# A change to a kernel

A Trainium2 kernel in Tile for eight cores. Each change is traced through the code before it is run; then its result is given, and at the end why.

## The inputs

From the reference program:

~~~python
kernel_name = 'mk_xattn_ffn_d1_seqx_r4_017173'
~~~

The reference program's inputs, by name, type and shape, before any split over the cores:

~~~text
x: bfloat16 [16, 256, 256]
ctx_1024: bfloat16 [16, 256, 256]
L0_xattn_Wi: bfloat16 [256, 256]
L0_xattn_bi: bfloat16 [256]
L0_xattn_Wg: bfloat16 [256, 256]
L0_xattn_bg: bfloat16 [256]
L0_xattn_A: bfloat16 [256, 256]
L0_xattn_Bm: bfloat16 [256, 256]
L0_xattn_Wo: bfloat16 [256, 256]
L0_xattn_bo: bfloat16 [256]
L0_xattn_decay: bfloat16 [1, 16, 1]
L0_ffn_w_gate: bfloat16 [1024, 256]
L0_ffn_w_up: bfloat16 [1024, 256]
L0_ffn_w_down: bfloat16 [256, 1024]
~~~

## The kernel

This version passes the check below.

~~~python
from concourse import bass, mybir
from concourse.masks import make_identity
F32 = mybir.dt.float32
BF16 = mybir.dt.bfloat16
I32 = mybir.dt.int32
ACT = mybir.ActivationFunctionType
ALU = mybir.AluOpType
AX = mybir.AxisListType
L = 4
K = 256 // L
NB = 2
NT = NB * K
PAD = 2
SWEEPS = 3
TOL = 2.0 ** -7
MAGIC = 1.5 * 2.0 ** 23
TMAGIC = 192.0
D = 256
INNER = 1024
GROUPS = [list(range(8))]
def input_shard_spec():
    ax = ("core_a", "core_b", "hbm")
    return {"x": (ax, None, None), "ctx_1024": (ax, None, None)}
def kernel(tc, ins, outs):
    nc = tc.nc
    v, s, g, t, sy = nc.vector, nc.scalar, nc.gpsimd, nc.tensor, nc.sync
    out = outs[0]
    with tc.sbuf_pool(name="const", bufs=1) as cp, tc.sbuf_pool(name="work", bufs=3) as wp, \
            tc.psum_pool(name="ps", bufs=2) as pp, tc.psum_pool(name="po", bufs=1) as pp1:
        def ps(tag, dtype=F32, n=512):
            pool = pp if tag in "TGU" else pp1
            return pool.tile([128, n], dtype, name="p" + tag, tag=tag)
        def col(n, nm, dt=F32):
            return cp.tile([128, n], dt, name=nm)
        def load(eng, nm, src, shape):
            z = cp.tile(shape, BF16, name=nm)
            eng.dma_start(out=z[:], in_=src)
            return z
        def row(eng, nm):
            return load(eng, "r" + nm, ins["L0_xattn_" + nm].rearrange("(o d) -> o d", o=1), [1, D])
        def mat(eng, nm):
            return load(eng, "n" + nm, ins["L0_xattn_" + nm].rearrange("(c p) i -> p c i", p=128), [128, 2, D])
        small = {}
        ctx = load(sy, "ctx", ins["ctx_1024"].rearrange("b (k j) d -> (b k) j d", j=L), [128, L, D])
        xt = load(s, "xt", ins["x"].rearrange("b (k j) d -> (b k) j d", j=L), [128, L, D])
        dec_row = load(sy, "dec_row", ins["L0_xattn_decay"].rearrange("a h c -> a (h c)"), [1, 16])
        small["Wi"] = mat(sy, "Wi")
        bi_row = row(sy, "bi")
        small["Wg"] = mat(sy, "Wg")
        bg_row = row(sy, "bg")
        small["Bm"] = mat(sy, "Bm")
        small["A"] = mat(sy, "A")
        wgate = load(sy, "wgate", ins["L0_ffn_w_gate"].rearrange("(c p) i -> p c i", p=128), [128, 8, D])
        wup = load(sy, "wup", ins["L0_ffn_w_up"].rearrange("(c p) i -> p c i", p=128), [128, 8, D])
        small["Wo"] = mat(sy, "Wo")
        bo_row = row(sy, "bo")
        wdown = load(sy, "wdown", ins["L0_ffn_w_down"].rearrange("(c p) i -> p c i", p=128), [128, 2, INNER])
        idb = col(128, "idb", BF16)
        make_identity(nc, idb[:])
        dummy = col(1, "dummy")
        v.memset(dummy[:], 0.0)
        s.activation(dummy[:], dummy[:], ACT.Silu)
        onesb = col(128, "onesb", BF16)
        v.memset(onesb[:], 1.0)
        ones_row = cp.tile([1, 256], BF16, name="ones_row")
        v.memset(ones_row[:], 1.0)
        onesf = col(1, "onesf")
        v.memset(onesf[:], 1.0)
        neghalf = col(L, "neghalf")
        v.memset(neghalf[:], -0.5)
        magicb = col(1, "magicb")
        v.memset(magicb[:], MAGIC)
        dec = col(2, "dec")
        dec_rep = cp.tile([1, D], BF16, name="dec_rep")
        idf = col(128, "idf")
        onesff = col(128, "onesff")
        kv = cp.tile([128, 2, NB, 256], F32, name="kv")
        rr = cp.tile([128, 2, NB, 256], F32, name="rr")
        st6 = cp.tile([128, L, 6], F32, name="st6")
        mv = cp.tile([128, L, 2], F32, name="mv")
        rs, nmr = col(L, "rs"), col(L, "nmr")
        bghalf = col(2, "bghalf")
        wT = {}
        wmean, wscl = col(3, "wmean"), col(3, "wscl")
        wguT = [cp.tile([128, 2, INNER], BF16, name="wguT%d" % i) for i in range(2)]
        wdT = cp.tile([128, 8, D], BF16, name="wdT")
        big = [(w, w[:].rearrange("p c i -> p (c i)")) for w in (wgate, wup, wdown)]
        xh = cp.tile([128, L, D], F32, name="xh")
        rrj = rr[:].rearrange("p h b (k j) -> p h j (b k)", j=L)
        GJ = 2
        NG = GJ * NT
        gate = [[cp.tile([128, GJ, 2, K], BF16, name="gate%d%d" % (q, b)) for b in range(NB)] for q in range(L // GJ)]
        cc = [[cp.tile([128, GJ, 2, K], BF16, name="cc%d%d" % (q, b)) for b in range(NB)] for q in range(L // GJ)]
        st = [[cp.tile([128, 2, K], BF16, name="st%d%d" % (j, b)) for b in range(NB)] for j in range(L - 1)]
        se = [[cp.tile([128, 2, PAD + K], BF16, name="se%d%d" % (j, b)) for b in range(NB)] for j in range(2)]
        def ctx_T(hf):
            cps = ps("T", BF16, 512)
            cps3 = cps[:].rearrange("p (j n) -> p j n", j=L)
            for j in range(L):
                t.transpose(cps3[:, j, :], ctx[:, j, hf * 128:(hf + 1) * 128], idb[:])
            s.activation(kv[:, hf].rearrange("p b (k j) -> p (b k) j", j=L),
                         cps3.rearrange("p j n -> p n j"), ACT.Square)
        def stats(q):
            h = slice(2 * q, 2 * q + 2)
            for i in range(2 * q, 2 * q + 2):
                v.bn_stats(st6[:, i, :], xt[:, i, :])
                v.bn_aggr(mv[:, i, :], st6[:, i, :])
            ve = col(2, "ve%d" % q)
            g.tensor_scalar(ve[:], mv[:, h, 1], 1e-5, None, op0=ALU.add)
            g.tensor_tensor(rs[:, h], ve[:], neghalf[:, 0:2], op=ALU.pow)
        def neg_mean(q):
            h = slice(2 * q, 2 * q + 2)
            v.scalar_tensor_tensor(nmr[:, h], mv[:, h, 0], -1.0, rs[:, h], op0=ALU.mult, op1=ALU.mult)
        def scan(hf):
            for b in range(NB):
                v.tensor_tensor_scan(rr[:, hf, b, :], dec[:, hf:hf + 1].to_broadcast([128, 256]), kv[:, hf, b, :], 0.0,
                                     op0=ALU.mult, op1=ALU.add)
        def small_T(nm):
            p = ps("T", BF16, 512)
            p3 = p[:].rearrange("p (i o) -> p i o", i=2)
            for oc in range(2):
                for ic in range(2):
                    t.transpose(p3[:, ic, oc * 128:(oc + 1) * 128], small[nm][:, oc, ic * 128:(ic + 1) * 128], idb[:])
            d = cp.tile([128, 2, D], BF16, name="t" + nm)
            s.copy(d[:], p3)
            wT[nm] = d
        def neg_half_A():
            d2 = cp.tile([128, 2, D], BF16, name="tAh")
            g.tensor_scalar(d2[:], wT["A"][:], -0.5, 0.0, op0=ALU.mult, op1=ALU.add)
            wT["Ah"] = d2
        wabs = [cp.tile([128, 2048], BF16, name="wabs%d" % i) for i in range(3)]
        wpart = col(3, "wpart")
        def prep_abs(i, q):
            sl = slice(q * 1024, (q + 1) * 1024)
            v.tensor_scalar(wabs[i][:, sl].bitcast(mybir.dt.uint16), big[i][1][:, sl].bitcast(mybir.dt.uint16), 0x7FFF,
                            None, op0=ALU.bitwise_and)
        def prep_sum(i):
            pw = ps("T")
            for q in range(16):
                t.matmul(pw[:, 0:1], wabs[i][:, q * 128:(q + 1) * 128], onesb[:, 0:1], start=(q == 0), stop=(q == 15))
            v.tensor_copy(wpart[:, i:i + 1], pw[:, 0:1])
        def prep_mean(i):
            pw = ps("T")
            t.matmul(pw[:, 0:1], onesff[:], wpart[:, i:i + 1], start=True, stop=True)
            v.tensor_scalar(wmean[:, i:i + 1], pw[:, 0:1], 1.0 / (D * INNER), 1e-5, op0=ALU.mult, op1=ALU.max)
            v.reciprocal(wscl[:, i:i + 1], wmean[:, i:i + 1])
        def prep_scale(i, q):
            sl = slice(q * 1024, (q + 1) * 1024)
            wf = big[i][1]
            g.tensor_scalar(wf[:, sl], wf[:, sl], wscl[:, i:i + 1], TMAGIC, op0=ALU.mult, op1=ALU.add)
        def prep_clip(i, q):
            sl = slice(q * 1024, (q + 1) * 1024)
            wf = big[i][1]
            v.tensor_scalar(wf[:, sl], wf[:, sl], TMAGIC - 1.0, TMAGIC + 1.0, op0=ALU.max, op1=ALU.min)
        def prep_T(i, q):
            w = big[i][0]
            p = ps("T", BF16, 512)
            if i < 2:
                oh, ic = q // 2, q % 2
                for c in range(4):
                    t.transpose(p[:, c * 128:(c + 1) * 128], w[:, oh * 4 + c, ic * 128:(ic + 1) * 128], idb[:])
                d = wguT[i][:, ic, oh * 512:(oh + 1) * 512]
            else:
                for c in range(2):
                    for oc in range(2):
                        t.transpose(p[:, c * 256 + oc * 128:c * 256 + (oc + 1) * 128],
                                    w[:, oc, (q * 2 + c) * 128:(q * 2 + c + 1) * 128], idb[:])
                d = wdT[:, q * 2:(q + 1) * 2, :].rearrange("p c o -> p (c o)")
            s.activation(d[:, 0:256], p[:, 0:256], ACT.Copy, bias=-TMAGIC)
            v.tensor_scalar(d[:, 256:512], p[:, 256:512], -TMAGIC, None, op0=ALU.add)
        def high(z):
            return z[:].rearrange("p h n -> p (h n)").bitcast(BF16).rearrange("p (h n e) -> p h n e", h=2, e=2)[:, :, :, 1]
        def group(q):
            def gt(nm, dt):
                return cp.tile([128, 2, NG], dt, name="%s%d" % (nm, q))
            def mm(p, w, part, start, stop):
                for m in range(2):
                    for k in range(2):
                        t.matmul(p[:, m * NG:(m + 1) * NG], wT[w][:, k, m * 128:(m + 1) * 128], part[:, k, :],
                                 start=start and m == 0 and k == 0, stop=stop and m == 1 and k == 1,
                                 skip_group_check=True)
            neg_mean(q)
            for j in range(q * GJ, (q + 1) * GJ):
                s.activation(xh[:, j, :], xt[:, j, :], ACT.Identity, bias=nmr[:, j:j + 1], scale=rs[:, j:j + 1])
            p = ps("G")
            p4 = p[:].rearrange("p (h j n) -> p h j n", h=2, j=GJ)
            for j in range(GJ):
                for hf in range(2):
                    t.transpose(p4[:, hf, j, :], xh[:, q * GJ + j, hf * 128:(hf + 1) * 128], idf[:])
            pi = ps("U")
            for m in range(2):
                t.matmul(pi[:, m * NG:(m + 1) * NG], bi_row[:, m * 128:(m + 1) * 128], ones_row[:, :NG],
                         start=(m == 0), stop=False, skip_group_check=True)
            yield
            ret, retl = gt("ret", F32), gt("retl", BF16)
            for hf in range(2):
                v.tensor_tensor(ret[:, hf].rearrange("p (j n) -> p j n", j=GJ), p4[:, hf],
                                rrj[:, hf, q * GJ:(q + 1) * GJ, :], op=ALU.mult)
            mm(pi, "Wi", high(ret), False, False)
            yield
            v.tensor_tensor(retl[:], ret[:], high(ret), op=ALU.subtract)
            mm(pi, "Wi", retl, False, True)
            inp, inpl = gt("inp", F32), gt("inpl", BF16)
            s.copy(inp[:], pi[:].rearrange("p (h n) -> p h n", h=2))
            yield
            ph = ps("G")
            mm(ph, "Wg", high(inp), True, False)
            pc = ps("OP"[q])
            mm(pc, "Bm", high(inp), True, False)
            v.tensor_tensor(inpl[:], inp[:], high(inp), op=ALU.subtract)
            mm(ph, "Wg", inpl, False, True)
            yield
            mm(pc, "Bm", inpl, False, False)
            th, uu, ul = gt("th", F32), gt("uu", F32), gt("ul", BF16)
            for m in range(2):
                s.activation(th[:, m], ph[:, m * NG:(m + 1) * NG], ACT.Tanh, bias=bghalf[:, m:m + 1], scale=0.5)
            v.scalar_tensor_tensor(uu[:], th[:], 1.0, inp[:], op0=ALU.subtract, op1=ALU.mult)
            mm(pc, "Ah", high(uu), False, False)
            yield
            v.tensor_tensor(ul[:], uu[:], high(uu), op=ALU.subtract)
            mm(pc, "Ah", ul, False, True)
            for b in range(NB):
                g.tensor_scalar(gate[q][b][:].rearrange("p j h k -> p h j k"),
                                th[:].rearrange("p h (j b k) -> p h j b k", j=GJ, b=NB)[:, :, :, b, :],
                                0.5, 0.5, op0=ALU.mult, op1=ALU.add)
            for b in range(NB):
                s.copy(cc[q][b][:].rearrange("p j h k -> p h j k"),
                       pc[:].rearrange("p (h j b k) -> p h j b k", h=2, j=GJ, b=NB)[:, :, :, b, :])
            yield
        ordered = {mybir.EngineType.PE, mybir.EngineType.DVE, mybir.EngineType.Activation, mybir.EngineType.Pool}
        with tc.manual_schedule(engines=ordered):
            pwarm = ps("G")
            for _ in range(22):
                t.matmul(pwarm[:, 0:128], onesb[:], onesb[:], start=True, stop=True)
            v.tensor_copy(idf[:], idb[:])
            v.memset(onesff[:], 1.0)
            ctx_T(0)
            ctx_T(1)
            stats(0)
            v.tensor_copy(dec_rep[:].rearrange("o (h r) -> o h r", h=16),
                          dec_row[:].unsqueeze(2).to_broadcast([1, 16, 16]))
            pdc = ps("O")
            for m in range(2):
                t.matmul(pdc[:, m:m + 1], dec_rep[:, m * 128:(m + 1) * 128], ones_row[:, 0:1], start=True, stop=True)
            stats(1)
            v.tensor_copy(dec[:], pdc[:, 0:2])
            scan(0)
            small_T("Wi")
            g0, g1 = group(0), group(1)
            next(g0)
            small_T("Wg")
            pb = ps("P")
            for m in range(2):
                t.matmul(pb[:, m:m + 1], bg_row[:, m * 128:(m + 1) * 128], ones_row[:, 0:1], start=True, stop=True)
            scan(1)
            next(g1)
            next(g0)
            small_T("Bm")
            prep_abs(0, 0)
            next(g1)
            small_T("A")
            neg_half_A()
            next(g0)
            next(g1)
            v.tensor_scalar(bghalf[:], pb[:, 0:2], 0.5, None, op0=ALU.mult)
            prep_abs(0, 1)
            next(g0)
            prep_sum(0)
            next(g1)
            prep_mean(0)
            prep_abs(1, 0)
            next(g0)
            prep_scale(0, 0)
            prep_abs(1, 1)
            next(g1)
            prep_sum(1)
            prep_mean(1)
            next(g0)
            prep_abs(2, 0)
            next(g1)
            prep_scale(0, 1)
        small_T("Wo")
        prep_clip(0, 0)
        prep_abs(2, 1)
        prep_sum(2)
        prep_mean(2)
        for z in se:
            for b in range(NB):
                g.memset(z[b][:, :, 0:PAD], 0.0)
        def step(b, j, prev, dst, first):
            p = ps("GU"[b], F32, 2 * K)
            p3 = p[:].rearrange("p (h k) -> p h k", h=2)
            t.matmul(p[:], idb[:], cc[j // GJ][b][:, j % GJ].rearrange("p h k -> p (h k)"), start=True, stop=first,
                     skip_group_check=True)
            if not first:
                x = wp.tile([128, 2, K], BF16, name="gs%d" % b)
                v.tensor_tensor(x[:], gate[j // GJ][b][:, j % GJ], prev, op=ALU.mult)
                for k in range(2):
                    for m in range(2):
                        t.matmul(p3[:, m, :], wT["A"][:, k, m * 128:(m + 1) * 128], x[:, k, :], start=False,
                                 stop=(k == 1 and m == 1), skip_group_check=True)
            s.activation(dst, p3, ACT.Tanh)
        def sweep(src, dst, first=False, between=None):
            for j in range(L):
                for b in range(NB):
                    prev = src[b][:, :, PAD - 1:PAD - 1 + K] if j == 0 else st[j - 1][b][:]
                    step(b, j, prev, dst[b][:, :, PAD:] if j == L - 1 else st[j][b][:], first and j == 0)
                if between:
                    between()
        def chain(*fs):
            return lambda: [f() for f in fs]
        def P(f, *a):
            return lambda: f(*a)
        pieces = [chain(P(prep_T, 0, 0), P(prep_clip, 0, 1), P(prep_scale, 1, 0)),
                  chain(P(prep_T, 0, 1), P(prep_scale, 1, 1)),
                  chain(P(prep_T, 0, 2), P(prep_clip, 1, 0)),
                  chain(P(prep_T, 0, 3), P(prep_scale, 2, 0)),
                  chain(P(prep_T, 1, 0), P(prep_clip, 1, 1), P(prep_scale, 2, 1)),
                  P(prep_T, 1, 1),
                  chain(P(prep_T, 1, 2), P(prep_clip, 2, 0)),
                  chain(P(prep_T, 1, 3), P(prep_clip, 2, 1)),
                  P(prep_T, 2, 0), P(prep_T, 2, 1), P(prep_T, 2, 2), P(prep_T, 2, 3)]
        def piece():
            if pieces:
                pieces.pop(0)()
        for m in range(SWEEPS):
            sweep(se[(m + 1) % 2], se[m % 2], m == 0, piece)
        last = se[(SWEEPS - 1) % 2]
        old = se[SWEEPS % 2]
        dd = cp.tile([128, NB, 2, K], F32, name="dd")
        for b in range(NB):
            v.tensor_tensor(dd[:, b], last[b][:, :, PAD:], old[b][:, :, PAD:], op=ALU.subtract)
        dmx, bad = col(1, "dmx"), col(1, "bad")
        v.tensor_reduce(dmx[:], dd[:].rearrange("p b h n -> p (b h n)"), axis=AX.X, op=ALU.max,
                        apply_absolute_value=True)
        v.tensor_scalar(bad[:], dmx[:], TOL, None, op0=ALU.is_gt)
        pf = ps("P")
        t.matmul(pf[0:1, 0:1], bad[:], onesf[:], start=True, stop=True)
        flag = cp.tile([1, 1], I32, name="flag")
        v.tensor_copy(flag[:], pf[0:1, 0:1])
        every = [cp.tile([128, 8, D], BF16, name="every%d" % j) for j in range(L)]
        mine = [cp.tile([128, D], BF16, name="mine%d" % j) for j in range(L)]
        keep = [{nm: cp.tile([128] + shape, dt, name="%s_%d" % (nm, j)) for nm, shape, dt in
                 (("x2", [D], F32), ("xqT", [2, 128], BF16), ("ag", [2], F32))} for j in range(L)]
        ov = out.rearrange("(r b) (k j) d -> (b k) r j d", r=8, j=L)
        def wt(shape, dt, nm):
            return wp.tile([128] + shape, dt, name=nm)
        def head(j):
            kp = keep[j]
            po = ps("O", F32, D)
            t.matmul(po[:], ones_row[:, 0:128], bo_row[:], start=True, stop=False, skip_group_check=True)
            t.matmul(po[:], idb[:], xt[:, j, :], start=False, stop=False, skip_group_check=True)
            for k in range(2):
                for b in range(NB):
                    sj = last[b][:, k, PAD:] if j == L - 1 else st[j][b][:, k, :]
                    t.matmul(po[b * K:(b + 1) * K, :], sj, wT["Wo"][:, k, :], start=False, stop=(k == 1),
                             skip_group_check=True)
            f6, fm = wt([6], F32, "f6"), wt([2], F32, "fm")
            v.bn_stats(f6[:], po[:])
            v.bn_aggr(fm[:], f6[:])
            s.copy(kp["x2"][:], po[:])
            fv, fr = wt([1], F32, "fv"), wt([1], F32, "fr")
            g.tensor_scalar(fv[:], fm[:, 1:2], 1e-5, None, op0=ALU.add)
            g.tensor_tensor(fr[:], fv[:], neghalf[:, 0:1], op=ALU.pow)
            xc, am = wt([D], F32, "xc"), wt([1], F32, "am")
            v.tensor_scalar(xc[:], po[:], fm[:, 0:1], None, op0=ALU.subtract)
            v.tensor_reduce(am[:], xc[:], axis=AX.X, op=ALU.max, apply_absolute_value=True)
            t1, sc = wt([1], F32, "t1"), wt([1], F32, "sc")
            v.tensor_scalar(t1[:], am[:], fr[:], 1e-5, op0=ALU.mult, op1=ALU.max)
            v.reciprocal(sc[:], t1[:])
            v.tensor_scalar(sc[:], sc[:], fr[:], 127.0, op0=ALU.mult, op1=ALU.mult)
            v.tensor_scalar(xc[:], xc[:], sc[:], MAGIC, op0=ALU.mult, op1=ALU.add)
            xq = wt([D], BF16, "xq")
            v.tensor_scalar(xq[:], xc[:], MAGIC + 127.0, MAGIC, op0=ALU.min, op1=ALU.subtract)
            g.tensor_scalar(kp["ag"][:], wmean[:, 0:2], t1[:], 1.0 / 127.0, op0=ALU.mult, op1=ALU.mult)
            pt = ps("T", BF16, 256)
            for k in range(2):
                t.transpose(pt[:, k * 128:(k + 1) * 128], xq[:, k * 128:(k + 1) * 128], idb[:])
            v.tensor_scalar(kp["xqT"][:].rearrange("p k n -> p (k n)"), pt[:], -128.0, None, op0=ALU.max)
        hid = [{} for _ in range(L)]
        def mid(j):
            kp = keep[j]
            sg, hh, hm = wt([INNER], F32, "sg"), wt([INNER], F32, "hh"), wt([2], F32, "hm")
            hid[j].update(hh=hh, hm=hm)
            for q in range(2):
                sl = slice(q * 512, (q + 1) * 512)
                pg, pu = ps("G"), ps("U")
                for k in range(2):
                    t.matmul(pg[:], kp["xqT"][:, k, :], wguT[0][:, k, sl], start=(k == 0), stop=(k == 1))
                for k in range(2):
                    t.matmul(pu[:], kp["xqT"][:, k, :], wguT[1][:, k, sl], start=(k == 0), stop=(k == 1))
                s.activation(sg[:, sl], pg[:], ACT.Silu, scale=kp["ag"][:, 0:1])
                v.tensor_tensor(hh[:, sl], sg[:, sl], pu[:], op=ALU.mult)
                v.tensor_reduce(hm[:, q:q + 1], hh[:, sl], axis=AX.X, op=ALU.max, apply_absolute_value=True)
        def tail(j):
            kp = keep[j]
            hh, hm = hid[j]["hh"], hid[j]["hm"]
            t2, hs, hd = wt([1], F32, "t2"), wt([1], F32, "hs"), wt([1], F32, "hd")
            v.tensor_tensor(t2[:], hm[:, 0:1], hm[:, 1:2], op=ALU.max)
            v.tensor_scalar(t2[:], t2[:], kp["ag"][:, 1:2], 1e-5, op0=ALU.mult, op1=ALU.max)
            v.reciprocal(hs[:], t2[:])
            v.tensor_scalar(hs[:], hs[:], kp["ag"][:, 1:2], 127.0, op0=ALU.mult, op1=ALU.mult)
            g.tensor_scalar(hd[:], t2[:], wmean[:, 2:3], 1.0 / 127.0, op0=ALU.mult, op1=ALU.mult)
            hq, hqT = wt([INNER], BF16, "hq"), wt([8, 128], BF16, "hqT")
            pd = ps("P", F32, D)
            for q in range(2):
                sl = slice(q * 512, (q + 1) * 512)
                s.activation(hh[:, sl], hh[:, sl], ACT.Identity, bias=magicb[:], scale=hs[:])
                g.tensor_scalar(hq[:, sl], hh[:, sl], 1.0, -MAGIC, op0=ALU.mult, op1=ALU.add)
                pq = ps("T", BF16, 512)
                for c in range(4):
                    t.transpose(pq[:, c * 128:(c + 1) * 128], hq[:, (q * 4 + c) * 128:(q * 4 + c + 1) * 128], idb[:])
                v.tensor_scalar(hqT[:, q * 4:(q + 1) * 4, :].rearrange("p c n -> p (c n)"), pq[:], 127.0, -128.0,
                                op0=ALU.min, op1=ALU.max)
                for c in range(q * 4, (q + 1) * 4):
                    t.matmul(pd[:], hqT[:, c, :], wdT[:, c, :], start=(c == 0), stop=(c == 7))
            v.scalar_tensor_tensor(mine[j][:], pd[:], hd[:], kp["x2"][:], op0=ALU.mult, op1=ALU.add)
        head(0)
        while pieces:
            piece()
        head(1)
        rv = nc.values_load(flag[0:1, 0:1], min_val=0, max_val=128)
        with tc.If(rv > 0):
            with tc.For_i(0, K, 1):
                sweep(last, last)
            head(0)
            head(1)
        with tc.collective(replica_groups=GROUPS, shared_outs=[e[:] for e in every], sems=L) as c:
            def send(j):
                inc = c.remote_dma_broadcast_einops(every[j][:], mine[j][:], remote_sem=c.sems[j],
                                                    repeat="R p f -> S p R f")
                c.wait_inc(c.sems[j], inc, acquire=[every[j][:]])
                (sy, s)[j % 2].dma_start(out=ov[:, :, j, :], in_=every[j][:])
            for j in range(L):
                mid(j)
                tail(j)
                send(j)
                if j + 2 < L:
                    head(j + 2)
~~~

## The check

Each version is built for the chip and then run in the instruction-level simulator with its race detector on. The run must end, and the outputs must be finite and agree with the reference within bounds. A version can fail by a data race, a semaphore race, a deadlock, NaN or inf, wrong values, a read of memory that it has not written, or a refusal by the build. The simulator fills memory that was never written with NaN and refuses most reads of bytes that still belong to an earlier tile. Tile gives a tile its slot at its first write; tiles of one tag take their slots in the order in which the code first writes them, while other ready work may be reordered; a deadlock over slots is found when the kernel is built.

## Change 1, to the kernel above

~~~diff
--- before.py
+++ after.py
@@ -21,15 +21,176 @@
 def input_shard_spec():
     ax = ("core_a", "core_b", "hbm")
     return {"x": (ax, None, None), "ctx_1024": (ax, None, None)}
+PE, DVE, ACTE, POOL, SP = "pe", "dve", "act", "pool", "sp"
+ENGINES = {mybir.EngineType.PE, mybir.EngineType.DVE, mybir.EngineType.Activation, mybir.EngineType.Pool}
+SAME = {PE: 0.0, DVE: 0.13, ACTE: 0.15, POOL: 0.12, SP: 0.0}
+CROSS = 0.17
+def _size(ap):
+    d = str(ap.dtype)
+    return 4 if "32" in d else 2 if "16" in d else 1
+def _region(ap):
+    pstride, pn = ap.ap[0]
+    pstride = max(pstride, 1)
+    p0, off = divmod(ap.offset, pstride)
+    if pn == 1 and len(ap.ap) > 1:
+        ext = sum((n - 1) * abs(st) for st, n in ap.ap[1:]) + 1
+    else:
+        ext = sum((n - 1) * abs(st) for st, n in ap.ap[1:]) + 1
+    z = _size(ap)
+    return ap.tensor.name, p0, p0 + pn, off * z, (off + ext) * z
+def _free(ap):
+    n = 1
+    for _, c in ap.ap[1:]:
+        n *= c
+    return n
+def _overlap(a, b):
+    return a[0] == b[0] and a[1] < b[2] and b[1] < a[2] and a[3] < b[4] and b[3] < a[4]
+class Plan:
+    def __init__(self, psum):
+        self.psum = psum
+        self.nodes = []
+        self.writes, self.reads = {}, {}
+        self.arrive = {}
+    def add(self, eng, dur, issue, reads, writes, boost=0.0):
+        i = len(self.nodes)
+        pred, start = {}, 0.0
+        def dep(j):
+            lat = SAME[eng] if self.nodes[j][0] == eng else CROSS
+            pred[j] = max(pred.get(j, 0.0), lat)
+        rr = [_region(a) for a in reads]
+        ww = [_region(a) for a in writes]
+        for r in rr:
+            start = max(start, self.arrive.get(r[0], 0.0))
+            for w, j in self.writes.get(r[0], ()):
+                if _overlap(r, w):
+                    dep(j)
+        for r in ww:
+            start = max(start, self.arrive.get(r[0], 0.0))
+            bank = eng == PE and r[0] in self.psum
+            for w, j in self.writes.get(r[0], ()):
+                if _overlap(r, w) or bank and self.nodes[j][0] == PE:
+                    dep(j)
+            for w, j in self.reads.get(r[0], ()):
+                if _overlap(r, w):
+                    dep(j)
+        for r in ww:
+            self.writes[r[0]] = [(w, j) for w, j in self.writes.get(r[0], ())
+                                 if not (r[1] <= w[1] and w[2] <= r[2] and r[3] <= w[3] and w[4] <= r[4])
+                                 or (eng == PE and r[0] in self.psum)][-24:]
+            self.reads[r[0]] = [(w, j) for w, j in self.reads.get(r[0], ())
+                                if not (r[1] <= w[1] and w[2] <= r[2] and r[3] <= w[3] and w[4] <= r[4])]
+            self.writes[r[0]].append((r, i))
+        for r in rr:
+            self.reads.setdefault(r[0], []).append((r, i))
+        self.nodes.append((eng, dur, issue, pred, start, boost))
+    def issue(self):
+        n = len(self.nodes)
+        succ = [[] for _ in range(n)]
+        for i, nd in enumerate(self.nodes):
+            for j, lat in nd[3].items():
+                succ[j].append((i, lat))
+        rank = [0.0] * n
+        for i in range(n - 1, -1, -1):
+            nd = self.nodes[i]
+            rank[i] = nd[1] + nd[5] + max([lat + rank[k] for k, lat in succ[i]], default=0.0)
+        left = [len(nd[3]) for nd in self.nodes]
+        ready = [nd[4] for nd in self.nodes]
+        avail = {e: [] for e in SAME}
+        for i in range(n):
+            if left[i] == 0:
+                avail[self.nodes[i][0]].append(i)
+        free = dict.fromkeys(SAME, 0.0)
+        order = []
+        while len(order) < n:
+            best = None
+            for e, c in avail.items():
+                if not c:
+                    continue
+                first = max(free[e], min(ready[i] for i in c))
+                pick = max((i for i in c if ready[i] <= first + 0.03), key=lambda i: (rank[i], -i))
+                at = max(first, ready[pick])
+                if best is None or at < best[0]:
+                    best = (at, e, pick)
+            at, e, i = best
+            avail[e].remove(i)
+            end = at + self.nodes[i][1]
+            free[e] = end
+            order.append(i)
+            for k, lat in succ[i]:
+                ready[k] = max(ready[k], end + lat)
+                left[k] -= 1
+                if left[k] == 0:
+                    avail[self.nodes[k][0]].append(k)
+        for i in order:
+            self.nodes[i][2]()
+def _cost(eng, op, out, ins, ptr):
+    n = _free(out)
+    f32 = any(_size(a) == 4 for a in ins + [out])
+    if eng == PE:
+        return 0.02 + n * 0.00048 * (2 if _size(ins[0]) == 4 and n > 1 else 1)
+    if eng == ACTE:
+        return 0.055 + n * 0.00083 + 0.045 * ptr
+    if eng == POOL:
+        if op == "tensor_tensor":
+            return 0.35 + 0.155 * n
+        return 0.15 + n * (0.00095 if n > 16 else 0.01)
+    if op == "tensor_reduce" or op == "bn_stats":
+        return 0.067 + _free(ins[0]) * 0.00105
+    if op == "tensor_tensor_scan":
+        return 0.067 + n * 0.00201
+    if op in ("tensor_scalar", "tensor_copy"):
+        r = 0.00104 / 4 if not f32 else 0.00104 / 2
+        return 0.067 + n * r + 0.06 * ptr
+    if op == "tensor_tensor" and not f32:
+        return 0.067 + n * 0.00052
+    return 0.067 + n * 0.00105
+class Rec:
+    def __init__(self, box, eng, name):
+        self.box, self.eng, self.name = box, eng, name
+    def __getattr__(self, op):
+        f = getattr(self.eng, op)
+        def call(*args, **kw):
+            plan = self.box[0]
+            if plan is None:
+                return f(*args, **kw)
+            aps = [a for a in list(args) + list(kw.values()) if hasattr(a, "tensor") and hasattr(a, "ap")]
+            out = kw.get("out", args[0] if args else None)
+            writes = [out] + ([kw["accum_out"]] if kw.get("accum_out") is not None else [])
+            reads = [a for a in aps if not any(a is w for w in writes)]
+            ptr = sum(1 for a in reads if _free(a) == 1 and _free(out) > 4)
+            plan.add(self.name, _cost(self.name, op, out, reads or [out], ptr), lambda: f(*args, **kw), reads, writes)
+        return call
 def kernel(tc, ins, outs):
     nc = tc.nc
-    v, s, g, t, sy = nc.vector, nc.scalar, nc.gpsimd, nc.tensor, nc.sync
+    box = [None]
+    v, s, g, t = (Rec(box, e, n) for e, n in ((nc.vector, DVE), (nc.scalar, ACTE), (nc.gpsimd, POOL), (nc.tensor, PE)))
+    sy = nc.sync
     out = outs[0]
-    with tc.sbuf_pool(name="const", bufs=1) as cp, tc.sbuf_pool(name="work", bufs=3) as wp, \
-            tc.psum_pool(name="ps", bufs=2) as pp, tc.psum_pool(name="po", bufs=1) as pp1:
+    with tc.sbuf_pool(name="const", bufs=1) as cp, tc.psum_pool(name="ps", bufs=1) as pp:
+        banks = [pp.tile([128, 512], F32, name="bank%d" % i, tag="bank%d" % i) for i in range(8)]
+        psum = {z[:].tensor.name for z in banks}
+        rings = {"T": [0, 1], "G": [2, 3], "U": [4, 5], "O": [6], "P": [7]}
         def ps(tag, dtype=F32, n=512):
-            pool = pp if tag in "TGU" else pp1
-            return pool.tile([128, n], dtype, name="p" + tag, tag=tag)
+            r = rings[tag]
+            r.append(r.pop(0))
+            z = banks[r[-1]][:]
+            return (z if dtype == F32 else z.bitcast(dtype))[:, 0:n]
+        slots = {}
+        def wt(shape, dt, nm, bufs=2):
+            ring = slots.setdefault(nm, [])
+            if len(ring) < bufs:
+                z = cp.tile([128] + shape, dt, name="%s_%d" % (nm, len(ring)))
+                ring.append(z)
+                return z
+            ring.append(ring.pop(0))
+            return ring[-1]
+        def start_plan(arrive={}):
+            box[0] = Plan(psum)
+            box[0].arrive = arrive
+        def end_plan():
+            plan, box[0] = box[0], None
+            with tc.manual_schedule(engines=ENGINES):
+                plan.issue()
         def col(n, nm, dt=F32):
             return cp.tile([128, n], dt, name=nm)
         def load(eng, nm, src, shape):
@@ -42,7 +203,7 @@
             return load(eng, "n" + nm, ins["L0_xattn_" + nm].rearrange("(c p) i -> p c i", p=128), [128, 2, D])
         small = {}
         ctx = load(sy, "ctx", ins["ctx_1024"].rearrange("b (k j) d -> (b k) j d", j=L), [128, L, D])
-        xt = load(s, "xt", ins["x"].rearrange("b (k j) d -> (b k) j d", j=L), [128, L, D])
+        xt = load(nc.scalar, "xt", ins["x"].rearrange("b (k j) d -> (b k) j d", j=L), [128, L, D])
         dec_row = load(sy, "dec_row", ins["L0_xattn_decay"].rearrange("a h c -> a (h c)"), [1, 16])
         small["Wi"] = mat(sy, "Wi")
         bi_row = row(sy, "bi")
@@ -227,63 +388,60 @@
                 s.copy(cc[q][b][:].rearrange("p j h k -> p h j k"),
                        pc[:].rearrange("p (h j b k) -> p h j b k", h=2, j=GJ, b=NB)[:, :, :, b, :])
             yield
-        ordered = {mybir.EngineType.PE, mybir.EngineType.DVE, mybir.EngineType.Activation, mybir.EngineType.Pool}
-        with tc.manual_schedule(engines=ordered):
-            pwarm = ps("G")
-            for _ in range(22):
-                t.matmul(pwarm[:, 0:128], onesb[:], onesb[:], start=True, stop=True)
-            v.tensor_copy(idf[:], idb[:])
-            v.memset(onesff[:], 1.0)
-            ctx_T(0)
-            ctx_T(1)
-            stats(0)
-            v.tensor_copy(dec_rep[:].rearrange("o (h r) -> o h r", h=16),
-                          dec_row[:].unsqueeze(2).to_broadcast([1, 16, 16]))
-            pdc = ps("O")
-            for m in range(2):
-                t.matmul(pdc[:, m:m + 1], dec_rep[:, m * 128:(m + 1) * 128], ones_row[:, 0:1], start=True, stop=True)
-            stats(1)
-            v.tensor_copy(dec[:], pdc[:, 0:2])
-            scan(0)
-            small_T("Wi")
-            g0, g1 = group(0), group(1)
-            next(g0)
-            small_T("Wg")
-            pb = ps("P")
-            for m in range(2):
-                t.matmul(pb[:, m:m + 1], bg_row[:, m * 128:(m + 1) * 128], ones_row[:, 0:1], start=True, stop=True)
-            scan(1)
-            next(g1)
-            next(g0)
-            small_T("Bm")
-            prep_abs(0, 0)
-            next(g1)
-            small_T("A")
-            neg_half_A()
-            next(g0)
-            next(g1)
-            v.tensor_scalar(bghalf[:], pb[:, 0:2], 0.5, None, op0=ALU.mult)
-            prep_abs(0, 1)
-            next(g0)
-            prep_sum(0)
-            next(g1)
-            prep_mean(0)
-            prep_abs(1, 0)
-            next(g0)
-            prep_scale(0, 0)
-            prep_abs(1, 1)
-            next(g1)
-            prep_sum(1)
-            prep_mean(1)
-            next(g0)
-            prep_abs(2, 0)
-            next(g1)
-            prep_scale(0, 1)
+        start_plan({z[:].tensor.name: at for z, at in (
+            (ctx, 2.7), (xt, 3.4), (dec_row, 4.0), (small["Wi"], 4.0), (bi_row, 5.0), (small["Wg"], 5.2), (bg_row, 6.0),
+            (small["Bm"], 6.4), (small["A"], 7.0), (wgate, 9.0), (wup, 10.6), (small["Wo"], 11.0), (bo_row, 11.0),
+            (wdown, 12.6))})
+        v.memset(onesff[:], 1.0)
+        pwarm = ps("G")
+        for _ in range(22):
+            t.matmul(pwarm[:, 0:128], onesb[:], onesb[:], start=True, stop=True)
+        v.tensor_copy(idf[:], idb[:])
+        ctx_T(0)
+        ctx_T(1)
+        stats(0)
+        stats(1)
+        v.tensor_copy(dec_rep[:].rearrange("o (h r) -> o h r", h=16),
+                      dec_row[:].unsqueeze(2).to_broadcast([1, 16, 16]))
+        pdc = ps("O")
+        for m in range(2):
+            t.matmul(pdc[:, m:m + 1], dec_rep[:, m * 128:(m + 1) * 128], ones_row[:, 0:1], start=True, stop=True)
+        v.tensor_copy(dec[:], pdc[:, 0:2])
+        small_T("Wi")
+        small_T("Wg")
+        pb = ps("P")
+        for m in range(2):
+            t.matmul(pb[:, m:m + 1], bg_row[:, m * 128:(m + 1) * 128], ones_row[:, 0:1], start=True, stop=True)
+        v.tensor_scalar(bghalf[:], pb[:, 0:2], 0.5, None, op0=ALU.mult)
+        small_T("Bm")
+        small_T("A")
+        neg_half_A()
+        scan(0)
+        scan(1)
+        g0, g1 = group(0), group(1)
+        for z in (g0, g1):
+            next(z)
+        def prep_a(i):
+            prep_abs(i, 0)
+            prep_abs(i, 1)
+            prep_sum(i)
+            prep_mean(i)
+            prep_scale(i, 0)
+            prep_scale(i, 1)
+            prep_clip(i, 0)
+            prep_clip(i, 1)
+        for z in (g0, g1):
+            next(z)
+            next(z)
+        prep_a(0)
+        for z in (g0, g1):
+            next(z)
+        prep_a(1)
+        for _ in range(2):
+            for z in (g0, g1):
+                next(z)
         small_T("Wo")
-        prep_clip(0, 0)
-        prep_abs(2, 1)
-        prep_sum(2)
-        prep_mean(2)
+        prep_a(2)
         for z in se:
             for b in range(NB):
                 g.memset(z[b][:, :, 0:PAD], 0.0)
@@ -293,7 +451,7 @@
             t.matmul(p[:], idb[:], cc[j // GJ][b][:, j % GJ].rearrange("p h k -> p (h k)"), start=True, stop=first,
                      skip_group_check=True)
             if not first:
-                x = wp.tile([128, 2, K], BF16, name="gs%d" % b)
+                x = wt([2, K], BF16, "gs%d" % b)
                 v.tensor_tensor(x[:], gate[j // GJ][b][:, j % GJ], prev, op=ALU.mult)
                 for k in range(2):
                     for m in range(2):
@@ -307,22 +465,10 @@
                     step(b, j, prev, dst[b][:, :, PAD:] if j == L - 1 else st[j][b][:], first and j == 0)
                 if between:
                     between()
-        def chain(*fs):
-            return lambda: [f() for f in fs]
-        def P(f, *a):
-            return lambda: f(*a)
-        pieces = [chain(P(prep_T, 0, 0), P(prep_clip, 0, 1), P(prep_scale, 1, 0)),
-                  chain(P(prep_T, 0, 1), P(prep_scale, 1, 1)),
-                  chain(P(prep_T, 0, 2), P(prep_clip, 1, 0)),
-                  chain(P(prep_T, 0, 3), P(prep_scale, 2, 0)),
-                  chain(P(prep_T, 1, 0), P(prep_clip, 1, 1), P(prep_scale, 2, 1)),
-                  P(prep_T, 1, 1),
-                  chain(P(prep_T, 1, 2), P(prep_clip, 2, 0)),
-                  chain(P(prep_T, 1, 3), P(prep_clip, 2, 1)),
-                  P(prep_T, 2, 0), P(prep_T, 2, 1), P(prep_T, 2, 2), P(prep_T, 2, 3)]
+        pieces = [(i, q) for i in range(3) for q in range(4)]
         def piece():
             if pieces:
-                pieces.pop(0)()
+                prep_T(*pieces.pop(0))
         for m in range(SWEEPS):
             sweep(se[(m + 1) % 2], se[m % 2], m == 0, piece)
         last = se[(SWEEPS - 1) % 2]
@@ -343,8 +489,6 @@
         keep = [{nm: cp.tile([128] + shape, dt, name="%s_%d" % (nm, j)) for nm, shape, dt in
                  (("x2", [D], F32), ("xqT", [2, 128], BF16), ("ag", [2], F32))} for j in range(L)]
         ov = out.rearrange("(r b) (k j) d -> (b k) r j d", r=8, j=L)
-        def wt(shape, dt, nm):
-            return wp.tile([128] + shape, dt, name=nm)
         def head(j):
             kp = keep[j]
             po = ps("O", F32, D)
@@ -363,13 +507,15 @@
             g.tensor_scalar(fv[:], fm[:, 1:2], 1e-5, None, op0=ALU.add)
             g.tensor_tensor(fr[:], fv[:], neghalf[:, 0:1], op=ALU.pow)
             xc, am = wt([D], F32, "xc"), wt([1], F32, "am")
-            v.tensor_scalar(xc[:], po[:], fm[:, 0:1], None, op0=ALU.subtract)
+            nm = wt([1], F32, "nm")
+            g.tensor_scalar(nm[:], fm[:, 0:1], -1.0, 0.0, op0=ALU.mult, op1=ALU.add)
+            s.activation(xc[:], po[:], ACT.Identity, bias=nm[:])
             v.tensor_reduce(am[:], xc[:], axis=AX.X, op=ALU.max, apply_absolute_value=True)
             t1, sc = wt([1], F32, "t1"), wt([1], F32, "sc")
             v.tensor_scalar(t1[:], am[:], fr[:], 1e-5, op0=ALU.mult, op1=ALU.max)
             v.reciprocal(sc[:], t1[:])
             v.tensor_scalar(sc[:], sc[:], fr[:], 127.0, op0=ALU.mult, op1=ALU.mult)
-            v.tensor_scalar(xc[:], xc[:], sc[:], MAGIC, op0=ALU.mult, op1=ALU.add)
+            s.activation(xc[:], xc[:], ACT.Identity, bias=magicb[:], scale=sc[:])
             xq = wt([D], BF16, "xq")
             v.tensor_scalar(xq[:], xc[:], MAGIC + 127.0, MAGIC, op0=ALU.min, op1=ALU.subtract)
             g.tensor_scalar(kp["ag"][:], wmean[:, 0:2], t1[:], 1.0 / 127.0, op0=ALU.mult, op1=ALU.mult)
@@ -380,7 +526,7 @@
         hid = [{} for _ in range(L)]
         def mid(j):
             kp = keep[j]
-            sg, hh, hm = wt([INNER], F32, "sg"), wt([INNER], F32, "hh"), wt([2], F32, "hm")
+            sg, hh, hm = wt([INNER], F32, "sg"), wt([INNER], F32, "hh%d" % j, 1), wt([2], F32, "hm%d" % j, 1)
             hid[j].update(hh=hh, hm=hm)
             for q in range(2):
                 sl = slice(q * 512, (q + 1) * 512)
@@ -415,25 +561,35 @@
                 for c in range(q * 4, (q + 1) * 4):
                     t.matmul(pd[:], hqT[:, c, :], wdT[:, c, :], start=(c == 0), stop=(c == 7))
             v.scalar_tensor_tensor(mine[j][:], pd[:], hd[:], kp["x2"][:], op0=ALU.mult, op1=ALU.add)
-        head(0)
+        EARLY = 3
         while pieces:
             piece()
-        head(1)
+        for j in range(EARLY):
+            head(j)
+        mid(0)
+        end_plan()
         rv = nc.values_load(flag[0:1, 0:1], min_val=0, max_val=128)
         with tc.If(rv > 0):
             with tc.For_i(0, K, 1):
                 sweep(last, last)
-            head(0)
-            head(1)
+            for j in range(EARLY):
+                head(j)
+            mid(0)
         with tc.collective(replica_groups=GROUPS, shared_outs=[e[:] for e in every], sems=L) as c:
             def send(j):
-                inc = c.remote_dma_broadcast_einops(every[j][:], mine[j][:], remote_sem=c.sems[j],
-                                                    repeat="R p f -> S p R f")
-                c.wait_inc(c.sems[j], inc, acquire=[every[j][:]])
-                (sy, s)[j % 2].dma_start(out=ov[:, :, j, :], in_=every[j][:])
-            for j in range(L):
+                def go():
+                    inc = c.remote_dma_broadcast_einops(every[j][:], mine[j][:], remote_sem=c.sems[j],
+                                                        repeat="R p f -> S p R f")
+                    c.wait_inc(c.sems[j], inc, acquire=[every[j][:]])
+                    sy.dma_start(out=ov[:, :, j, :], in_=every[j][:])
+                box[0].add(POOL, 0.4, go, [mine[j][:]], [every[j][:]], boost=20.0 - 2.0 * j)
+            start_plan()
+            tail(0)
+            send(0)
+            for j in range(1, L):
+                if j == L - 1:
+                    head(j)
                 mid(j)
                 tail(j)
                 send(j)
-                if j + 2 < L:
-                    head(j + 2)
+            end_plan()
~~~

### Trace

1. The hunks, in order.
- `Plan`, `Rec`, `_region`, `_cost`: calls on `v, s, g, t` are recorded, list-scheduled, then emitted by `plan.issue()`.
- The PSUM pools become eight tiles `bank0..7`; `ps` hands out views of them by `rings`.
- `wp` becomes `wt`, a Python ring over `cp` tiles.
- `xt` is loaded by `nc.scalar`.
- The prologue is rewritten as a plan, with `prep_a` replacing the interleaved prep calls.
- `gs` uses `wt`, and `pieces` holds only `prep_T`.
- In `head`, two DVE ops move to ACT and `nm` is new.
- `hh` and `hm` get a name per j.
- Three heads and `mid(0)` come before the `If` and are repeated in it.
- The sends become Pool nodes, and all output DMAs go on `sy`.

2. Does recording lose an operand? `aps` takes every positional or keyword value that has `tensor` and `ap`. `bias=nmr[:, j:j + 1]`, `scale=hs[:]` and `prev` are all APs. `out` is `args[0]`, or the `out` keyword where given. The lambda binds `f`, `args`, `kw` inside one call, so nothing is bound late. Closed.

3. Can pruning drop a dependency? A write W removes older writes and reads that lie inside its region, but W took a dependency on each of them first. A later access that meets the removed region also meets W, so the order is transitive. `_region` uses an outer extent, so strided views only gain edges. Example: the `se` pad memset covers elements 0..67 and `dst` covers 2..131; the memset is not inside `dst`, so it stays, and `prev` at 1..130 meets both.

4. Does `[-24:]` cut a needed write? The longest list belongs to a bank. `pc` takes 8 + 8 + 8 + 8 = 32 matmuls, so the first 8 fall out. Each PE write depends on the other PE writes listed for its bank, forming a chain. The two `s.copy` readers meet the last 8, which include m=0 and m=1, and through the chain the first 8. `ph` has 16, `pi` 18, `prep_sum` 16. No SBUF tensor collects 24 live disjoint writes: `wguT` has 8 and `kv` 2.

5. Are accumulation bits kept right under reordering? The Trainium skill's PSUM page says a starting matmul clears bits over the whole bank in its quadrants, not data. The clause `bank and self.nodes[j][0] == PE` keeps all PE writes of one bank in written order, so no second group's start can fall inside the first. A start may be emitted before another engine has read other columns of the old contents, for instance the DVE half of `prep_T`, bytes 512..1023, behind a transpose into bytes 0..255. The old bytes survive, because overlapping writes carry a WAR edge through `self.reads`. The concurrent access to one bank is serialised by Tile's own bank tracking at emission.

6. Does a ring hand out a bank whose old reader is recorded later? G: `pwarm` bank 2, g0 `p` bank 3, g1 `p` bank 2; both are read at trip 2 of the generators, before `ph` takes 3 and then 2. U: `pi` 4 and 5, copied to `inp` at trip 3. O: `pdc` is copied to `dec` before g0's `pc`. P: `pb` is read by `bghalf` before g1's `pc`. T is consumed at once everywhere. Later, `po` in bank 6 is read by `bn_stats`, `s.copy` and `s.activation` within the same `head`. `pf` in bank 7 is read by `flag` before any `pd`. Eight tiles of 2 KiB fill exactly eight banks.

7. Do the generators run to their end with inputs ready? Each has 6 yields; the calls are 1, 2, 1, 2, so 6. `wT["Wi"]`, `"Wg"`, `"Bm"`, `"A"`, `"Ah"` exist in Python before the first use, and both scans precede trip 2. `prep_a` runs abs, sum, mean, scale, clip, and every `prep_T` follows. `prep_abs` reads the raw weight through a bitcast while `prep_scale` overwrites it; the region is converted to bytes by `_size`, so the WAR edge exists provided the view keeps its tensor name. The lines print no rename; the same condition carries `high(ret)` and the bf16 bank views.

8. Can the emitted order deadlock? `order` is a topological order of the recorded program, so every instruction's producers are emitted before it. `cp` tiles have unique names and one slot each, so no slot waits for another tile. Names such as `nm_0`, `xc_1`, `hh0_0` collide with nothing in `keep` (`x2_0`, `xqT_0`, `ag_0`) or in `group` (`ret0`).

9. `wt` reuse. The third head takes back `xc_0`; the plan sees both uses and adds the WAR edge. `sg`: `mid(0)` before the `If` makes `sg_0`; inside the `If` the ring has length 1, so `sg_1` is created there. After it, `mid(1)` takes `sg_0` and `mid(2)` takes `sg_1`. With the branch not taken, is `sg_1` read unwritten? `mid` writes `sg[:, sl]` by the Silu before the multiply reads it, for both halves, so no. `hh0` and `hm0` keep one tile each, so `tail(0)` reads whichever `mid(0)` ran last.

10. Operands of the new ops. `g.tensor_scalar(nm[:], fm[:, 0:1], -1.0, 0.0, ...)` is SBUF to SBUF on GpSimd, with no PSUM. `s.activation(xc[:], po[:], ACT.Identity, bias=nm[:])` reads fp32 PSUM, which ACT may. The second uses `scale=sc[:]` and `bias=magicb[:]`; the skill's ScalarE page says this is one fused multiply-add with a single rounding, so only a near tie can differ, and `tail` already rounds so. The `xc` value is the mean subtracted, as before.

11. Fallback. The `If` repeats heads 0..2 and `mid(0)`, exactly what was done early; head 3 comes after it. `box[0]` is None there, so calls go straight through.

12. Sends. `send` takes j as a parameter, and `go` uses that j. Node `add(POOL, ..., [mine[j][:]], [every[j][:]])` follows the write of `mine[j]`. Each j has its own `c.sems[j]` and `inc`. All cores run the same order, and core-to-core waits need only sends already issued, so no cycle appears even if the wait sits on Pool. The output DMA follows `wait_inc` in the same `go`, with `acquire` on `every[j]`. What a manual schedule inside a collective does is not printed.

13. Weighing: no step leads to a failure. The riskiest new access is the bank or weight read through a bitcast view, closed by byte regions keyed on `ap.tensor.name` and by Tile's own tracking at emission; next is `sg_1`, first created in the branch and closed by full writes in `mid`. The forecast is a pass.

Verdict before the run: it passes the check (chance of passing: 71 in 100).

### Result

The version passed the check.

## Why change 1 passed

A near version read memory that it had not written, or went out of bounds:

~~~text
concourse.bass_interp.WorkerFailure: Worker process crashed during simulation: 1 (exit code 1), 2 (exit code 1), 3 (exit code 1), 4 (exit code 1), 5 (exit code 1), 6 (exit code 1), 7 (exit code 1), 8 (exit code 1)
Worker 1 raised RuntimeError: Attempt to read data for sbuf tensor hm_1_1015 (id: 141) accessed memory that's uninitialized
(The other workers' errors are in this exception's `raised`, and on stderr.)
~~~

From that version to this one:

~~~diff
--- before.py
+++ after.py
@@ -527,5 +527,5 @@
         def mid(j):
             kp = keep[j]
-            sg, hh, hm = wt([INNER], F32, "sg"), wt([INNER], F32, "hh"), wt([2], F32, "hm")
+            sg, hh, hm = wt([INNER], F32, "sg"), wt([INNER], F32, "hh%d" % j, 1), wt([2], F32, "hm%d" % j, 1)
             hid[j].update(hh=hh, hm=hm)
             for q in range(2):
~~~

The weak spot is the hand-over from `mid(0)` to `tail(0)`. The change traces `mid(0)` twice, once before `with tc.If(rv > 0):` and once inside it, and `hid[j].update(hh=hh, hm=hm)` keeps only the tile of the later trace. Tracing runs in Python whether or not the arm is taken at run time.

In the near version, `wt([2], F32, "hm")` has two slots. The first trace creates `hm_0`. The trace in the arm finds a ring of length 1 and creates `hm_1`, which `hid[0]` then holds. With the arm not taken, only `hm_0` is written, and `tail(0)` opens with `v.tensor_tensor(t2[:], hm[:, 0:1], hm[:, 1:2], op=ALU.max)`. The message names that tile: `hm_1_1015`, uninitialized. `hh` had the same fault but is read later.

Here `wt([INNER], F32, "hh%d" % j, 1)` and `wt([2], F32, "hm%d" % j, 1)` give one tile per j, so both traces return the same tile and either path fills what `tail(0)` reads. `sg` may keep two slots, since `mid` writes each half before reading it.

The rule, from the code and the message: a tile read after a conditional must be written on the path that skips it. In the earlier kernel the arm held no `mid`, and `tail(j)` followed `mid(j)` directly.

On a chip. No chip run of this version is shown, and a pass in the simulator leaves that open.

The trace in hindsight. Step 9 decided it: "`hh0` and `hm0` keep one tile each". Step 13 ranked that below bitcast views and `sg_1`.

Step 4 is false in three counts. `mm` issues 2 × 2 = 4 matmuls, so "8 + 8 + 8 + 8 = 32" is 4 × 4 = 16 for `pc`, "`ph` has 16" is 8, and "`pi` 18" is 2 + 4 + 4 = 10. Hence "the first 8 fall out" is false too: no fill of a bank exceeds 24 writes, the largest being the 22 of `pwarm`.

The pass supports the bitcast views keeping their tensor name (step 7) and the manual schedule inside the collective (step 12). Step 12's doubt about a Pool wait is settled otherwise: by default `wait_inc` executes nothing and holds no engine.

To carry over. When code that allocates from a Python-side ring is traced both before and inside a runtime `If`, check which tile the later reader's variable holds, and that this tile is written when the arm is skipped.
